# A change to a kernel

A Trainium2 kernel in raw Bass. Each change is traced through the code before it is run; then its result is given, and at the end why.

## The inputs

The reference program's inputs, by name, type and shape:

~~~text
L0_attn_x: float32 [2, 1024, 128]
L0_attn_Wq: float32 [128, 128]
L0_attn_bq: float32 [128]
L0_attn_Wk: float32 [128, 128]
L0_attn_bk: float32 [128]
L0_attn_Wv: float32 [128, 128]
L0_attn_bv: float32 [128]
L0_attn_Wm: float32 [128, 128]
L0_attn_bm: float32 [128]
L0_ffn_Wg: float32 [16, 128]
L0_ffn_We_gate: float32 [16, 64, 128]
L0_ffn_We_up: float32 [16, 64, 128]
L0_ffn_We_down: float32 [16, 128, 64]
L0_ffn_Ws_gate: float32 [256, 128]
L0_ffn_Ws_up: float32 [256, 128]
L0_ffn_Ws_down: float32 [128, 256]
L0_ffn_Wsg: float32 [1, 128]
~~~

## The kernel

This version passes the check below. Parts that the changes do not touch are left out, as marked.

~~~python
import concourse.bass as bass
from concourse import mybir
from contextlib import ExitStack
F32 = mybir.dt.float32
F32R = mybir.dt.float32r
BF16 = mybir.dt.bfloat16
U32 = mybir.dt.uint32
ALU = mybir.AluOpType
ACT = mybir.ActivationFunctionType
AX = mybir.AxisListType
P = 128
D = 128
B, S = 2, 1024
T = B * S
NT = T // P
CH = 512
TC = CH // P
NCH = T // CH
E, MH, SH = 16, 64, 256
EH = E * MH + SH
NF = EH // P
NR = E + 1
H, HS = 16, 8
SCALE = HS ** -0.5
NQ = 4
HQ = H // NQ
TB = S // P
CB = S // CH
ROWS = 9 * HS
SHIFT = ROWS
VC = HS + 1
EPS = 1e-5
BIG = -1e30
HALF0 = [(0, h, i, 0) for i in range(TC) for h in range(HQ)]
HALF1 = [(1, h, i, p) for i in range(TC) for h in range(HQ) for p in range(2)]
OLD = 5
TURNS = HALF0[:OLD] + ["max1"] + HALF0[OLD:] + HALF1[:2] + ["max0"] + HALF1[2:]
NTURN = len(TURNS)
UNITS = [(cc, j) for cc in range(CB) for j in range(TC * (cc + 1))]
NU = len(UNITS)
NN = B * NQ
def unit_shape(cc, j):
    q0 = max(CH * cc, P * j)
    return q0, CH * (cc + 1) - q0, P * j >= CH * cc
def turn_no(N, k):
    if N == NN:
        return NN * NTURN - 1
    return N * NTURN + k - (1 if N or k > OLD else 0)
def turns_at():
    def cost(turn):
        half, h, i, piece = (0, 0, 0, 0) if isinstance(turn, str) else turn
        return 150 + (CH if half > piece else (i + 1) * P)
# ... lines 53 to 65 left out
TURNS_AT = turns_at()
EARLY = TURNS.index(HALF0[-1]) + 1
NPB = 3
G_BANK, U_BANKS, C_BANKS, Y_BANK, FRONT_BANK, SIDE_BANK = 0, (1, 2), (3, 4), 5, 6, 7
O_BANK, A_BANKS, ST_BANKS = 0, (1, 2, 3, 4), (5, 6, 7)
FRONT_BANK2 = 3
EARLY_KS = [k for k in range(EARLY) if k != OLD]
EARLY_TURNS = len(EARLY_KS)
def bank_of(a):
    return FRONT_BANK if a < EARLY_TURNS else A_BANKS[a % len(A_BANKS)]
def macaron(nc, x_in, w_gate, w_up, w_down, w_route, Wq, bq, Wk, bk, Wv, bv, Wm, bm, out):
    ctx = ExitStack()
    with ctx:
        def sb(name, shape, dt=F32):
            return ctx.enter_context(nc.sbuf_tensor(name, shape, dt))
        def sem(name):
            return ctx.enter_context(nc.semaphore(name))
# ... lines 83 to 149 left out
        qf = [v[:, 0:2 * CH].rearrange("p (s t) -> p s t", s=2) for v in spare]
        qr = [v[:, 2 * CH:4 * CH].rearrange("p (s t) -> p s t", s=2) for v in spare]
        qp = [v[:, 4 * CH:7 * CH].bitcast(BF16).rearrange("p (s a t) -> p s a t", s=2, a=3) for v in spare]
        ps = ctx.enter_context(nc.psum_tensor("ps", [P, 8, CH], F32))
        parts = nc.dram_tensor("parts", [B, CB, NQ, 2, 3, HS, HQ, CH], BF16, kind="Internal").ap()
# ... lines 155 to 170 left out
        vstep = sem("vstep")
        out_stored = sem("out_stored")
        FFN_SEMS = ("ve_ready", "pow_done", "xn_ready", "xT_psum", "xTh_ready", "xTl_ready", "lgT_psum", "lgT_ready",
# ... lines 174 to 182 left out
        qf_ready, part0_ready = sem("qf_ready"), sem("part0_ready")
        rest_ready = sem("rest_ready")
        part1_ready, part2_ready = sem("part1_ready"), sem("part2_ready")
        v_ready = sem("v_ready")
        parts_stored = sem("parts_stored")
# ... lines 188 to 191 left out
        o_ready = sem("o_ready")
        ot_psum, at_done = sem("ot_psum"), sem("at_done")
        atT_psum, atT_ready = sem("atT_psum"), sem("atT_ready")
        mo_psum, xa_added = sem("mo_psum"), sem("xa_added")
        blk = ctx.enter_context(nc.Block())
        def ge(eng, s, v):
            if v > 0:
                eng.wait_ge(s, v)
        def xs(c):
            return x[:, c * TC:(c + 1) * TC, :]
# ... lines 202 to 220 left out
            def store_parts(k):
                sp.wait_ge(part2_ready, k + 1)
                for n in range(NQ):
                    sp.dma_start(parts[k // CB, k % CB, n, :, :, :, :, :].rearrange("s a d h t -> (d h) (s a) t"),
                                 qp[k % 2][n * HQ * HS:(n + 1) * HQ * HS, :, :, :].rearrange("p s a t -> p (s a) t"))\
                        .then_inc(parts_stored, 16)
            def load_stack(b, n, chunks):
                for c in chunks:
                    def stacked(w, a0, a1):
                        return parts[b, c, n, w, a0:a1, :, :, :].rearrange("a d h t -> (a d) (h t)")
                    sp.dma_start(Ks[0:ROWS, n, c, :, :].rearrange("r h t -> r (h t)"),
                                 stacked(1, 0, 3).unsqueeze(0).broadcast_to([3, 3 * HS, HQ * CH])).then_inc(stack_loaded[n], 16)
                    for a in range(3):
                        sp.dma_start(Qs[a * 3 * HS:(a + 1) * 3 * HS, n, c, :, :].rearrange("r h t -> r (h t)"),
                                     stacked(0, a, a + 1).unsqueeze(0).broadcast_to([3, HS, HQ * CH])).then_inc(stack_loaded[n], 16)
                    if b and c == 0:
                        sp.dma_start(Qs[SHIFT:SHIFT + 2, n, :, :, :].rearrange("a c h t -> a (c h) t"),
                                     pads[0:2, 0, :].unsqueeze(1).broadcast_to([2, CB * HQ, CH])).then_inc(stack_loaded[n], 16)
            def load_shift(N, half):
                sp.wait_ge(a_done, (turn_no(N, TURNS.index("max0")) if half == 0 else turn_no(N + 1, OLD)) + 1)
                for part in range(2):
                    sp.dma_start(Qs[SHIFT + part:SHIFT + part + 1, N % NQ, half, :, :].rearrange("a h t -> a (h t)"),
                                 srow[:, half, part, :]).then_inc(shift_loaded[half], 16)
# ... lines 244 to 264 left out
                sp.wait_ge(ffn_sems[1]["y_added"], c + 1)
# ... lines 266 to 268 left out
        def _(pool):
            done = [0]
            def step(ins):
                done[0] += 1
                ins.then_inc(const_step, 1)
                pool.wait_ge(const_step, done[0])
            def inv_sqrt(k, ready, done, n):
                pool.wait_ge(ready, n + 1)
                pool.tensor_tensor(rstd[:, k, :], ve[:, k, :], neg_half[:], ALU.pow).then_inc(done, 1)
            def front(s, c):
                inv_sqrt(0, s["ve_ready"], s["pow_done"], c)
            def side(c):
                inv_sqrt(1, ve2_ready, pow2_done, c)
# ... lines 282 to 290 left out
            pool.memset(pads[:, 0, :], 0.0)
            pool.memset(pads[:, 1, :], 1.0).then_inc(pads_done, 1)
            step(pool.memset(sel[:], 0.0))
            routed = sel[:, 0:E * MH // P, :].rearrange("r f (s m) -> r f s m", m=MH)
            shared = sel[:, E * MH // P:NF, :]
            for part in range(3):
                pool.affine_select(out=routed, in_=routed, compare_op=ALU.not_equal, fill=1.0, base=-NR * part,
                                   pattern=[[-P // MH, E * MH // P], [-1, P // MH], [0, MH]], channel_multiplier=1)
                step(pool.affine_select(out=shared, in_=shared, compare_op=ALU.not_equal, fill=1.0,
                                        base=-NR * part - E, pattern=[[0, SH // P], [0, P]], channel_multiplier=1))
            pool.memset(ones_row[:], 1.0).then_inc(sel_done, 1)
            pool.wait_ge(high_parts, 4)
            pool.tensor_tensor(wdl[:], wd_in, wdh[:].bitcast(F32), ALU.subtract).then_inc(wdl_ready, 1)
            def low_h(s, g):
                if g < 0:
                    return
                pool.wait_ge(s["hh_ready"], g + 1)
                pool.tensor_tensor(hl[:, g % 2, :], hid_h[:, g % 2, :], hh[:, g % 2, :].bitcast(F32), ALU.subtract)\
                    .then_inc(s["hl_ready"], 1)
            for c in range(NCH):
                for f in range(NF):
                    low_h(s, c * NF + f - 2)
                    if f == 0 and c + 1 < NCH:
                        front(s, c + 1)
                    if c and f == 5:
                        side(c - 1)
                    if c == 0 and f == 3:
                        pool.memset(Vs[:], 1.0).then_inc(vpads_done, 1)
                    if c == 0 and f == 6:
                        step(pool.memset(mask[:], 0.0))
                        last = mask[:, CH - P:CH]
                        pool.affine_select(out=last, in_=last, compare_op=ALU.is_ge, fill=BIG, base=0,
                                           pattern=[[-1, P]], channel_multiplier=1).then_inc(mask_done, 1)
            low_h(s, NCH * NF - 2)
            low_h(s, NCH * NF - 1)
            side(NCH - 1)
            for U in range(NN * NU):
                cc, j = UNITS[U % NU]
                if unit_shape(cc, j)[2]:
                    pool.wait_ge(exp_done, (U + 1) * HQ)
                    v = pr[:, U % NPB, :, 0:P]
                    pool.affine_select(out=v, in_=v, compare_op=ALU.is_ge, fill=0.0, base=0,
# ... lines 333 to 344 left out
        def _(act):
            class Ffn:
                def __init__(self, s):
                    self.s = s
                def silu(self, c, f):
                    s, g = self.s, c * NF + f
                    act.wait_ge(s["g_psum"], g + 1)
                    ge(act, s["su_done"], g - 1)
                    act.activation(sg[:, f % 2, :], ps[:, G_BANK, :], ACT.Silu).then_inc(s["sg_ready"], 1)
                def evac_xT(self, c, bank=FRONT_BANK):
                    act.wait_ge(self.s["xT_psum"], c + 1)
                    act.activation(xTh[:, c % 2, :], ps[:, bank, :], ACT.Copy).then_inc(self.s["xTh_ready"], 1)
                def evac_lgT(self, c, bank=FRONT_BANK):
                    act.wait_ge(self.s["lgT_psum"], c + 1)
                    act.activation(lgT[:], ps[0:NR, bank, :], ACT.Copy).then_inc(self.s["lgT_ready"], 1)
                def tanh(self, c):
                    act.wait_ge(self.s["dz_ready"], c + 1)
                    act.activation(th[:], dz[:], ACT.Tanh, scale=0.5).then_inc(self.s["th_ready"], 1)
                def evac_cT(self, c, bank=FRONT_BANK):
                    act.wait_ge(self.s["cT_psum"], c + 1)
                    act.activation(cT[:, c % 2, :], ps[0:3 * NR, bank, 0:CH // 2].bitcast(BF16), ACT.Copy)\
                        .then_inc(self.s["cT_ready"], 1)
                def high_h(self, g):
                    if g < 0:
                        return
                    act.wait_ge(self.s["h_ready"], g + 1)
                    ge(act, self.s["h_used"], g - 1)
                    act.activation(hh[:, g % 2, :], hid_h[:, g % 2, :], ACT.Copy).then_inc(self.s["hh_ready"], 1)
                def evac_y(self, c):
                    act.wait_ge(self.s["h_used"], (c + 1) * NF)
                    ge(act, self.s["yb_psum"], c)
                    act.activation(yT, ps[:, Y_BANK, :], ACT.Copy).then_inc(self.s["yT_ready"], 1)
                def run(self, before):
                    for c in range(NCH):
                        for f in range(NF):
                            if c and f == 0:
                                self.evac_cT(c)
                            if c and f == 3:
                                self.evac_y(c - 1)
                            if c + 1 < NCH:
                                if f == 3:
                                    self.evac_xT(c + 1)
                                if f == 5:
                                    self.evac_lgT(c + 1)
                            before(c, f)
                            if c or f:
                                self.silu(c, f)
                            self.high_h(c * NF + f - 2)
                            if f == 7 and c + 1 < NCH:
                                self.tanh(c + 1)
                    self.high_h(NCH * NF - 2)
                    self.high_h(NCH * NF - 1)
                    self.evac_y(NCH - 1)
            def evac_xTa(k, bank=SIDE_BANK):
                act.wait_ge(xTa_psum, k + 1)
                ge(act, v_psum, k)
                act.activation(xTa[:], ps[:, bank, :], ACT.Copy).then_inc(xTa_ready, 1)
            def evac_qk(k, s):
                act.wait_ge(qk_psum, 2 * k + s + 1)
                ge(act, part2_ready, k)
                ge(act, parts_stored, k * NQ * 16)
                bias, scale = (bqs[:, 0:1], SCALE) if s == 0 else (bqk[:, 1:2], 1.0)
                act.activation(qf[k % 2][:, s, :], ps[:, SIDE_BANK, :], ACT.Identity, bias=bias, scale=scale).then_inc(qf_ready, 1)
                act.wait_ge(qf_ready, 2 * k + s + 1)
                act.activation(qp[k % 2][:, s, 0, :], qf[k % 2][:, s, :], ACT.Copy).then_inc(part0_ready, 1)
            def part1(k):
                act.wait_ge(rest_ready, k + 1)
                act.activation(qp[k % 2][:, :, 1, :], qr[k % 2], ACT.Copy).then_inc(part1_ready, 1)
            def side0(c, f):
                if f == 9 and c >= 1:
                    evac_xTa(c - 1)
                if c >= 2:
                    if f == 0:
                        evac_qk(c - 2, 0)
                    if f == 1:
                        evac_qk(c - 2, 1)
                    if f == 3:
                        part1(c - 2)
            def evac_o(K):
                N, cc = K // 2, K % 2
                act.wait_ge(pv_done, N * NU + (TC if cc == 0 else NU))
                if K == 0:
                    act.wait_ge(parts_stored, NCH * NQ * 16)
                act.activation(oT[:, N // NQ, N % NQ, cc * CH:(cc + 1) * CH], ps[:, O_BANK, :], ACT.Copy)\
                    .then_inc(o_ready, 1)
            def evac_atT(k, bank):
                act.wait_ge(atT_psum, k + 1)
                ge(act, mo_psum, k)
                act.activation(atT[:], ps[:, bank, :], ACT.Copy).then_inc(atT_ready, 1)
            def side1(c, f):
                if f == 7 and c < CB:
                    evac_atT(CB + c, SIDE_BANK)
            def high(w, src, loaded):
                act.wait_ge(loaded, 16)
                act.activation(w, src, ACT.Copy).then_inc(high_parts, 1)
# ... lines 440 to 449 left out
            act.wait_ge(attn_w_loaded, 8 * 16)
            act.mul(bqs[:], bqk[:, 0:1], SCALE).then_inc(bqs_ready, 1)
            act.wait_ge(bqs_ready, 1)
            first.run(side0)
            evac_qk(NCH - 2, 0)
            evac_qk(NCH - 2, 1)
            part1(NCH - 2)
            evac_xTa(NCH - 1, FRONT_BANK)
            evac_qk(NCH - 1, 0)
            evac_qk(NCH - 1, 1)
            part1(NCH - 1)
            second = Ffn(ffn_sems[1])
            for U in range(NN * NU):
                N, u = U // NU, U % NU
# ... lines 464 to 483 left out
            evac_o(2 * NN - 1)
            second.silu(0, 0)
            second.evac_cT(0, FRONT_BANK2)
            second.run(side1)
        @blk.tensor
        def _(pe):
            class Ffn:
                def __init__(self, s):
                    self.s = s
                def product(self, dst, high, low, c):
                    pe.matmul(dst, high, xTh[:, c % 2, :], start=True, stop=False)
                    pe.matmul(dst, high, xTl[:, c % 2, :], start=False, stop=False)
                    return pe.matmul(dst, low, xTh[:, c % 2, :], start=False, stop=True)
                def turn_x(self, c, bank=FRONT_BANK):
                    pe.wait_ge(self.s["xn_ready"], c + 1)
                    for t in range(TC):
                        ins = pe.transpose(ps[:, bank, t * P:(t + 1) * P], xn[:, 0, t, :], ident[:])
                    ins.then_inc(self.s["xT_psum"], 1)
                def logits(self, c, bank=FRONT_BANK):
                    pe.wait_ge(self.s["xTl_ready"], c + 1)
                    self.product(ps[0:NR, bank, :], wrh[:], wrl[:], c).then_inc(self.s["lgT_psum"], 1)
                def turn_logits(self, c, bank=FRONT_BANK):
                    pe.wait_ge(self.s["lgT_ready"], c + 1)
                    for t in range(TC):
                        ins = pe.transpose(ps[:, bank, t * NR:(t + 1) * NR], lgT[:, t * P:(t + 1) * P], ident[0:NR, 0:NR])
                    ins.then_inc(self.s["lg_psum"], 1)
                def turn_weights(self, c, bank=FRONT_BANK):
                    pe.wait_ge(self.s["cp_ready"], c + 1)
                    for t in range(TC):
                        ins = pe.transpose(ps[0:3 * NR, bank, 0:CH // 2].bitcast(BF16)[:, t * P:(t + 1) * P],
                                           cp[:, t, :, :].rearrange("p a r -> p (a r)"), identb[:])
                    ins.then_inc(self.s["cT_psum"], 1)
                def up(self, c, f):
                    s, g = self.s, c * NF + f
                    ge(pe, s["sg_ready"], g)
                    self.product(ps[:, G_BANK, :], wgh[:, f, :], wgl[:, f, :], c).then_inc(s["g_psum"], 1)
                    ge(pe, s["su_done"], g - 1)
                    self.product(ps[:, U_BANKS[f % 2], :], wuh[:, f, :], wul[:, f, :], c).then_inc(s["u_psum"], 1)
                def weights(self, c, f):
                    s, g = self.s, c * NF + f
                    if f == 0:
                        pe.wait_ge(s["cT_ready"], c + 1)
                    ge(pe, s["h_ready"], g - 1)
                    pe.matmul(ps[:, C_BANKS[f % 2], :], sel[:, f, :], cT[:, c % 2, :], start=True, stop=True)\
                        .then_inc(s["c_psum"], 1)
                def down(self, g):
                    if g < 0:
                        return
                    c, f = divmod(g, NF)
                    if g == 0:
                        pe.wait_ge(wdl_ready, 1)
                    pe.wait_ge(self.s["hh_ready"], g + 1)
                    if f == 0:
                        ge(pe, self.s["yT_ready"], c)
                    y, high = ps[:, Y_BANK, :], hh[:, f % 2, :]
                    pe.matmul(y, wdh[:, f, :], high, start=f == 0, stop=False)
                    pe.matmul(y, wdl[:, f, :], high, start=False, stop=False)
                    pe.wait_ge(self.s["hl_ready"], g + 1)
                    pe.matmul(y, wdh[:, f, :], hl[:, f % 2, :], start=False, stop=f == NF - 1).then_inc(self.s["h_used"], 1)
                def turn_y(self, c, bank=SIDE_BANK):
                    pe.wait_ge(self.s["yT_ready"], c + 1)
                    for t in range(TC):
                        ins = pe.transpose(ps[:, bank, t * P:(t + 1) * P], yT[:, t * P:(t + 1) * P], ident[:])
                    ins.then_inc(self.s["yb_psum"], 1)
                def run(self, early, after):
                    for c in range(NCH):
                        for f in range(NF):
                            early(c, f, 0)
                            if c or f:
                                self.up(c, f)
                            early(c, f, 1)
                            self.weights(c, f)
                            self.down(c * NF + f - 3)
                            if c + 1 < NCH:
                                if f == 2:
                                    self.turn_x(c + 1)
                                if f == 4:
                                    self.logits(c + 1)
                                if f == 5:
                                    self.turn_logits(c + 1)
                                if f == 9:
                                    self.turn_weights(c + 1)
                            after(c, f)
                    self.down(NCH * NF - 3)
                    self.down(NCH * NF - 2)
                    self.down(NCH * NF - 1)
            first, second = Ffn(ffn_sems[0]), Ffn(ffn_sems[1])
            def turn_xa(k, bank=SIDE_BANK):
                pe.wait_ge(xn2_ready, k + 1)
                for t in range(TC):
                    ins = pe.transpose(ps[:, bank, t * P:(t + 1) * P], xn[:, 1, t, :], ident[:])
                ins.then_inc(xTa_psum, 1)
            def project_qk(k, s):
                if s == 0:
                    pe.wait_ge(xTa_ready, k + 1)
                else:
                    pe.wait_ge(qf_ready, 2 * k + 1)
                pe.matmul(ps[:, SIDE_BANK, :], (wq, wk)[s][:], xTa[:], start=True, stop=True).then_inc(qk_psum, 1)
            def project_v(k):
                pe.wait_ge(qf_ready, 2 * k + 2)
                for t in range(TC):
                    ins = pe.matmul(ps[:, SIDE_BANK, t * P:(t + 1) * P], xTa[:, t * P:(t + 1) * P], wv[:],
                                    start=True, stop=True)
                ins.then_inc(v_psum, 1)
            def side0(c, f):
                if c >= 2:
                    if f == 0:
                        project_qk(c - 2, 1)
                    if f == 1:
                        project_v(c - 2)
                if c >= 1:
                    if f == 4:
                        ge(pe, v_ready, c - 1)
                        first.turn_y(c - 1)
                    if f == 8:
                        turn_xa(c - 1)
                    if f == 9:
                        project_qk(c - 1, 0)
            def a_turn(N, k):
                n, a = N % NQ, turn_no(N, k)
                if k == 0:
                    pe.wait_ge(stack_loaded[n], (4 if N == 0 else 8 if N < NQ else 17) * 16)
                    if N == 0:
                        pe.wait_ge(pads_loaded, 2 * 16)
                if N == 0 and k == EARLY:
                    pe.wait_ge(stack_loaded[0], 8 * 16)
                bank, turn = bank_of(a), TURNS[k]
                ge(pe, a_done, a if a < EARLY_TURNS else max(EARLY_TURNS, a - len(A_BANKS) + 1))
                if turn == "max0" or turn == "max1":
                    if turn == "max0":
                        half, M = 0, N
                        pe.wait_ge(a_done, turn_no(N, TURNS.index(HALF0[-1])) + 1)
                    else:
                        half, M = 1, N - 1
                        pe.wait_ge(max1_ready, M + 1)
                    pe.transpose(ps[0:HQ * TC, bank, 0:P],
                                 mmx[:, M % 2, half, :, :].rearrange("p h i -> p (h i)"), ident[:]).then_inc(a_psum, 1)
                    return
                half, h, i, piece = turn
                w = CH if half > piece else (i + 1) * P
                pe.matmul(ps[:, bank, 0:w], Qs[:, n, half, h, i * P:(i + 1) * P], Ks[:, n, piece, h, 0:w],
                          start=True, stop=True).then_inc(a_psum, 1)
            def early(c, f, half):
                if c == NCH - 1 and 2 * f < EARLY_TURNS:
                    if f == half == 0:
                        pe.wait_ge(first.s["cT_ready"], NCH)
                    a_turn(0, EARLY_KS[2 * f + half])
            def scores_t(U, h):
                N, (cc, j) = U // NU, UNITS[U % NU]
                n, i = N % NQ, U * HQ + h
                ge(pe, exp_done, i - 2)
                if h == 0 and j == 0:
                    pe.wait_ge(shift_loaded[cc], (N + 1) * 2 * 16)
                w = unit_shape(cc, j)[1]
                pe.matmul(ps[:, ST_BANKS[i % 3], 0:w],
                          Ks[:, n, j // TC, h, (j % TC) * P:(j % TC + 1) * P],
                          Qs[:, n, cc, h, CH - w:CH], start=True, stop=True).then_inc(st_psum, 1)
            def pv(U):
# ... lines 642 to 652 left out
                ins.then_inc(pv_done, 1)
            def turn_o(k, i, bank):
                for n in range(NQ):
                    t0 = (k % CB) * CH + i * P
                    ins = pe.transpose(ps[:, bank, n * P:(n + 1) * P], oT[:, k // CB, n, t0:t0 + P], ident[:])
                ins.then_inc(ot_psum, 1)
            def turn_at(k, bank):
                pe.wait_ge(at_done, (k + 1) * TC)
                for t in range(TC):
                    ins = pe.transpose(ps[:, bank, t * P:(t + 1) * P], at[:, t, :], ident[:])
                ins.then_inc(atT_psum, 1)
            def project_out(k, bank):
                pe.wait_ge(atT_ready, k + 1)
                for t in range(TC):
                    v = ps[:, bank, t * P:(t + 1) * P]
                    pe.matmul(v, atT[:, t * P:(t + 1) * P], wm[:], start=True, stop=False)
                    ins = pe.matmul(v, ones_row[:], bmr[:], start=False, stop=True)
                ins.then_inc(mo_psum, 1)
            def side1(c, f):
                k = CB + c
                if c < CB:
                    if f < TC:
                        if f == 0:
                            pe.wait_ge(o_ready, 2 * NN)
                            ge(pe, xa_added, k if c else 0)
                        else:
                            pe.wait_ge(at_done, k * TC + f)
                        turn_o(k, f, SIDE_BANK)
                    if f == 6:
                        ge(pe, second.s["y_added"], c)
                        turn_at(k, SIDE_BANK)
                    if f == 8:
                        project_out(k, SIDE_BANK)
                if c and f == 4:
                    if c < CB:
                        pe.wait_ge(at_done, (k + 1) * TC)
                    else:
                        pe.wait_ge(xa_added, NCH)
                    second.turn_y(c - 1)
            pe.wait_ge(ident_done, 1)
            first.turn_x(0)
            pe.wait_ge(wrl_ready, 1)
# ... lines 695 to 758 left out
        def _(dve):
            steps = [0]
            def step(ins):
                steps[0] += 1
                ins.then_inc(vstep, 1)
                dve.wait_ge(vstep, steps[0])
            def statistics(k, c, ready):
                for t in range(TC):
                    ins = dve.bn_stats(st[:, k, t, :], x[:, c * TC + t, :])
                step(ins)
                for t in range(TC):
                    ins = dve.bn_aggr(mv[:, k, t, :], st[:, k, t, :])
                step(ins)
                dve.tensor_scalar(ve[:, k, :], mv[:, k, :, 1], EPS, None, ALU.add).then_inc(ready, 1)
            def normalise_x(k, c, done, xn_ready):
                dve.wait_ge(done, c + 1)
                for t in range(TC):
                    ins = dve.tensor_scalar(xn[:, k, t, :], x[:, c * TC + t, :], mv[:, k, t, 0:1], rstd[:, k, t:t + 1],
                                            ALU.subtract, ALU.mult)
                ins.then_inc(xn_ready, 1)
            class Ffn:
                def __init__(self, s):
                    self.s = s
                def stats(self, c):
                    statistics(0, c, self.s["ve_ready"])
                def norm(self, c):
                    ge(dve, self.s["xT_psum"], c)
                    normalise_x(0, c, self.s["pow_done"], self.s["xn_ready"])
                def low_xT(self, c, bank=FRONT_BANK):
                    dve.wait_ge(self.s["xTh_ready"], c + 1)
                    dve.tensor_tensor(xTl[:, c % 2, :], ps[:, bank, :], xTh[:, c % 2, :].bitcast(F32), ALU.subtract)\
                        .then_inc(self.s["xTl_ready"], 1)
                def route(self, c, bank=FRONT_BANK):
                    s = self.s
                    dve.wait_ge(s["lg_psum"], c + 1)
                    dve.tensor_copy(lg[:], ps[:, bank, 0:TC * NR].rearrange("p (t r) -> p t r", r=NR)).then_inc(s["lg_read"], 1)
                    dve.wait_ge(s["lg_read"], c + 1)
                    for t in range(TC):
                        ins = dve.max(mx8[:, t, :], lg[:, t, 0:E])
                    step(ins)
                    dve.tensor_tensor(dz[:, 0, :], mx8[:, :, 1], mx8[:, :, 0], ALU.subtract)
                    dve.tensor_copy(dz[:, 1, :], lg[:, :, E]).then_inc(s["dz_ready"], 1)
                def experts(self, c):
                    for t in range(TC):
                        ins = dve.max_index(ix8[:, t, :], mx8[:, t, :], lg[:, t, 0:E])
                    step(ins)
                    step(dve.tensor_copy(ixf[:], ix8[:, :, 0:2]))
                    numbers = iota_e[:].unsqueeze(1).broadcast_to([P, TC, E])
                    dve.tensor_tensor(e1[:], numbers, ixf[:, :, 0:1].broadcast_to([P, TC, E]), ALU.is_equal)
                    step(dve.tensor_tensor(e2[:], numbers, ixf[:, :, 1:2].broadcast_to([P, TC, E]), ALU.is_equal))
                def weigh(self, c):
                    s = self.s
                    dve.wait_ge(s["th_ready"], c + 1)
                    step(dve.tensor_scalar(rw[:, 0:2, :], th[:], 1.0, 0.25, ALU.add, ALU.mult))
                    dve.tensor_copy(cf[:, :, E], rw[:, 1, :])
                    step(dve.tensor_scalar(rw[:, 2, :], rw[:, 0, :], -1.0, 0.5, ALU.mult, ALU.add))
                    dve.tensor_tensor(e1[:], e1[:], rw[:, 2, :].unsqueeze(2).broadcast_to([P, TC, E]), ALU.mult)
                    step(dve.tensor_tensor(e2[:], e2[:], rw[:, 0, :].unsqueeze(2).broadcast_to([P, TC, E]), ALU.mult))
                    step(dve.tensor_tensor(cf[:, :, 0:E], e1[:], e2[:], ALU.add))
                    ge(dve, s["cT_psum"], c)
                    step(dve.tensor_copy(cp[:, :, 0, :], cf[:]))
                    step(dve.tensor_tensor(cr[:], cf[:], cp[:, :, 0, :], ALU.subtract))
                    step(dve.tensor_copy(cp[:, :, 1, :], cr[:]))
                    dve.tensor_tensor(cp[:, :, 2, :], cr[:], cp[:, :, 1, :], ALU.subtract).then_inc(s["cp_ready"], 1)
                def times_u(self, g):
                    s, f = self.s, g % NF
                    dve.wait_ge(s["sg_ready"], g + 1)
                    dve.wait_ge(s["u_psum"], g + 1)
                    ge(dve, s["h_ready"], g - 2)
                    dve.tensor_tensor(su[:, g % 3, :], ps[:, U_BANKS[f % 2], :], sg[:, f % 2, :], ALU.mult).then_inc(s["su_done"], 1)
                def times_c(self, g):
                    if g < 0:
                        return
                    s, f = self.s, g % NF
                    dve.wait_ge(s["su_done"], g + 1)
                    dve.wait_ge(s["c_psum"], g + 1)
                    ge(dve, s["hl_ready"], g - 1)
                    dve.tensor_tensor(hid_h[:, f % 2, :], ps[:, C_BANKS[f % 2], :], su[:, g % 3, :], ALU.mult).then_inc(s["h_ready"], 1)
                def add_y(self, c, bank=SIDE_BANK):
                    dve.wait_ge(self.s["yb_psum"], c + 1)
                    dve.tensor_tensor(xs(c), ps[:, bank, :].rearrange("p (t d) -> p t d", d=D), xs(c), ALU.add)\
                        .then_inc(self.s["y_added"], 1)
                def run(self, early, after):
                    for c in range(NCH):
                        for f in range(NF):
                            early(c, f, 0)
                            self.times_u(c * NF + f)
                            if c and f == 5:
                                self.add_y(c - 1)
                            early(c, f, 1)
                            self.times_c(c * NF + f - 1)
                            if c + 1 < NCH:
                                if f == 0:
                                    self.stats(c + 1)
                                if f == 1:
                                    self.norm(c + 1)
                                if f == 3:
                                    self.low_xT(c + 1)
                                if f == 6:
                                    self.route(c + 1)
                                if f == 7:
                                    self.experts(c + 1)
                                if f == 8:
                                    self.weigh(c + 1)
                            after(c, f)
                    self.times_c(NCH * NF - 1)
            first, second = Ffn(ffn_sems[0]), Ffn(ffn_sems[1])
            def stats_a(k):
                dve.wait_ge(first.s["y_added"], k + 1)
                statistics(1, k, ve2_ready)
            def norm_a(k):
                ge(dve, xTa_psum, k)
                normalise_x(1, k, pow2_done, xn2_ready)
            def rest(k):
                dve.wait_ge(part0_ready, 2 * k + 2)
                dve.tensor_tensor(qr[k % 2], qf[k % 2], qp[k % 2][:, :, 0, :], ALU.subtract).then_inc(rest_ready, 1)
            def add_v(k):
                dve.wait_ge(v_psum, k + 1)
                j = (k % CB) * TC
                if k == 0:
                    dve.wait_ge(vpads_done, 1)
                dve.tensor_tensor(Vs[:, k // CB, j:j + TC, :, 0:HS],
                                  ps[:, SIDE_BANK, :].rearrange("p (t h d) -> p t h d", h=H, d=HS),
                                  bvb[:].rearrange("p (h d) -> p h d", d=HS).unsqueeze(1).broadcast_to([P, TC, H, HS]),
                                  ALU.add).then_inc(v_ready, 1)
            def part2(k):
                dve.wait_ge(part1_ready, k + 1)
                dve.tensor_tensor(qp[k % 2][:, :, 2, :], qr[k % 2], qp[k % 2][:, :, 1, :], ALU.subtract).then_inc(part2_ready, 1)
            def side0(c, f):
                if c >= 1:
                    if f == 5:
                        stats_a(c - 1)
                    if f == 7:
                        norm_a(c - 1)
                if c >= 2:
                    if f == 2:
                        rest(c - 2)
                    if f == 3:
                        add_v(c - 2)
                    if f == 4:
                        part2(c - 2)
            def early(c, f, half):
                if c == NCH - 1 and 2 * f < EARLY_TURNS:
                    a_turn(0, EARLY_KS[2 * f + half])
            def a_turn(N, k):
                a = turn_no(N, k)
                dve.wait_ge(a_psum, a + 1)
                bank, turn = bank_of(a), TURNS[k]
                if turn == "max0" or turn == "max1":
                    half = int(turn[3])
                    ge(dve, shift_loaded[half], (N - half) * 2 * 16)
                    step(dve.tensor_scalar(srow[:, half, 0, :], ps[0:HQ * TC, bank, 0:P], -1.0, None, ALU.mult))
                    dve.scalar_tensor_tensor(out=srow[:, half, 1, :], in0=ps[0:HQ * TC, bank, 0:P], scalar=-1.0,
                                             in1=srow[:, half, 0, :], op0=ALU.mult, op1=ALU.subtract).then_inc(a_done, 1)
                    return
                half, h, i, piece = turn
                dst = m2[:, N % 2, h, i, piece:piece + 1] if half else mmx[:, N % 2, 0, h, i:i + 1]
                if half > piece:
                    dve.reduce_max(dst, ps[:, bank, :], AX.X).then_inc(a_done, 1)
                else:
                    w = (i + 1) * P
                    dve.tensor_tensor_reduce(out=ps[:, bank, 0:w], in0=ps[:, bank, 0:w], in1=mask[:, CH - w:CH], scale=1.0,
                                             scalar=-3e38, op0=ALU.add, op1=ALU.max, accum_out=dst).then_inc(a_done, 1)
                if k == NTURN - 1:
                    dve.wait_ge(a_done, a + 1)
                    dve.tensor_tensor(mmx[:, N % 2, 1, :, :], m2[:, N % 2, :, :, 0], m2[:, N % 2, :, :, 1],
                                      ALU.max).then_inc(max1_ready, 1)
            def normalise(k, i, bank):
                dve.wait_ge(ot_psum, k * TC + i + 1)
                heads = ps[:, bank, :].rearrange("p (h v) -> p h v", v=32)
                step(dve.reciprocal(rec[:, i, :], heads[:, :, HS]))
                if i == 0:
                    ge(dve, atT_psum, k)
                dve.tensor_tensor(at[:, i, :].rearrange("p (h d) -> p h d", d=HS), heads[:, :, 0:HS],
                                  rec[:, i, :].unsqueeze(2).broadcast_to([P, H, HS]), ALU.mult).then_inc(at_done, 1)
            def add_out(k, bank):
                dve.wait_ge(mo_psum, k + 1)
                dve.tensor_tensor(xs(k), ps[:, bank, :].rearrange("p (t d) -> p t d", d=D), xs(k), ALU.add).then_inc(xa_added, 1)
            def side1(c, f):
                if c < CB:
                    if 1 <= f <= TC:
                        normalise(CB + c, f - 1, SIDE_BANK)
                    if f == 9:
                        add_out(CB + c, SIDE_BANK)
                        dve.wait_ge(xa_added, CB + c + 1)
            def low(n, w, src, high):
                dve.wait_ge(high_parts, n)
                dve.tensor_tensor(w, src, high.bitcast(F32), ALU.subtract).then_inc(low_parts, 1)
            dve.wait_ge(x_first_loaded, 16)
            first.stats(0)
            first.norm(0)
            dve.wait_ge(high_parts, 1)
            dve.tensor_tensor(wrl[:], wr_in, wrh[:].bitcast(F32), ALU.subtract).then_inc(wrl_ready, 1)
            first.low_xT(0)
            low(2, wgl[:], wg_in, wgh[:])
# ... lines 954 to 956 left out
            first.experts(0)
            first.weigh(0)
            dve.wait_ge(x_rest_loaded, 16)
            dve.wait_ge(attn_w_loaded, 8 * 16)
            first.run(early, side0)
            for k in range(EARLY, NTURN):
                a_turn(0, k)
                if k == EARLY + 3:
                    rest(NCH - 2)
                if k == EARLY + 4:
                    first.add_y(NCH - 1, FRONT_BANK)
                    stats_a(NCH - 1)
                if k == EARLY + 6:
                    part2(NCH - 2)
                if k == EARLY + 8:
                    norm_a(NCH - 1)
                if k == EARLY + 9:
                    add_v(NCH - 2)
                if k == EARLY + 20:
                    rest(NCH - 1)
                if k == EARLY + 22:
                    add_v(NCH - 1)
                if k == EARLY + 24:
                    part2(NCH - 1)
            for N in range(1, NN):
                for k in range(NTURN):
                    a_turn(N, k)
# ... lines 984 to 986 left out
            add_out(0, A_BANKS[1])
            dve.wait_ge(xa_added, 1)
            for i in range(TC):
                normalise(1, i, A_BANKS[i])
# ... lines 991 to 993 left out
            add_out(1, A_BANKS[1])
            dve.wait_ge(xa_added, 2)
            second.route(0, FRONT_BANK2)
            second.experts(0)
            second.weigh(0)
            second.run(lambda c, f, half: None, side1)
            second.add_y(NCH - 1)
_OUT = ("out_dram", (B, S, D))
def kernel(**inputs):
# ... lines 1003 to 1021 left out
    args = [nc.dram_tensor(n, v.shape, mybir.dt.from_np(v.dtype), kind="ExternalInput").ap() for n, v in arrays.items()]
    args.append(nc.dram_tensor(_OUT[0], (T, D), F32, kind="ExternalOutput").ap())
# ... lines 1024 to 1027 left out
~~~

## The check

Each version is built for the chip and then run in the instruction-level simulator with its race detector on. The run must end, and the outputs must be finite and agree with the reference within bounds. A version can fail by a data race, a semaphore race, a deadlock, NaN or inf, wrong values, a read of memory that it has not written, or a refusal by the build. The simulator fills memory that was never written with NaN and refuses most reads of bytes that still belong to an earlier tile.

## Change 1, to the kernel above

~~~diff
--- before.py
+++ after.py
@@ -71,6 +71,7 @@
 FRONT_BANK2 = 3
 EARLY_KS = [k for k in range(EARLY) if k != OLD]
 EARLY_TURNS = len(EARLY_KS)
+SECOND_Y = {(CB, 0): 0, (CB, 4): 1, (NCH - 1, 4): 2}
 def bank_of(a):
     return FRONT_BANK if a < EARLY_TURNS else A_BANKS[a % len(A_BANKS)]
 def macaron(nc, x_in, w_gate, w_up, w_down, w_route, Wq, bq, Wk, bk, Wv, bv, Wm, bm, out):
@@ -312,7 +313,7 @@
                     low_h(s, c * NF + f - 2)
                     if f == 0 and c + 1 < NCH:
                         front(s, c + 1)
-                    if c and f == 5:
+                    if c and f == 6:
                         side(c - 1)
                     if c == 0 and f == 3:
                         pool.memset(Vs[:], 1.0).then_inc(vpads_done, 1)
@@ -323,7 +324,17 @@
                                            pattern=[[-1, P]], channel_multiplier=1).then_inc(mask_done, 1)
             low_h(s, NCH * NF - 2)
             low_h(s, NCH * NF - 1)
+            def rest(k):
+                pool.wait_ge(part0_ready, 2 * k + 2)
+                pool.tensor_tensor(qr[k % 2], qf[k % 2], qp[k % 2][:, :, 0, :], ALU.subtract).then_inc(rest_ready, 1)
+            def part2(k):
+                pool.wait_ge(part1_ready, k + 1)
+                pool.tensor_tensor(qp[k % 2][:, :, 2, :], qr[k % 2], qp[k % 2][:, :, 1, :], ALU.subtract).then_inc(part2_ready, 1)
+            rest(NCH - 2)
             side(NCH - 1)
+            part2(NCH - 2)
+            rest(NCH - 1)
+            part2(NCH - 1)
             for U in range(NN * NU):
                 cc, j = UNITS[U % NU]
                 if unit_shape(cc, j)[2]:
@@ -374,11 +385,9 @@
                     act.wait_ge(self.s["h_used"], (c + 1) * NF)
                     ge(act, self.s["yb_psum"], c)
                     act.activation(yT, ps[:, Y_BANK, :], ACT.Copy).then_inc(self.s["yT_ready"], 1)
-                def run(self, before):
+                def run(self, before, after):
                     for c in range(NCH):
                         for f in range(NF):
-                            if c and f == 0:
-                                self.evac_cT(c)
                             if c and f == 3:
                                 self.evac_y(c - 1)
                             if c + 1 < NCH:
@@ -389,7 +398,10 @@
                             before(c, f)
                             if c or f:
                                 self.silu(c, f)
+                            if c and f == 0:
+                                self.evac_cT(c)
                             self.high_h(c * NF + f - 2)
+                            after(c, f)
                             if f == 7 and c + 1 < NCH:
                                 self.tanh(c + 1)
                     self.high_h(NCH * NF - 2)
@@ -401,11 +413,12 @@
                 act.activation(xTa[:], ps[:, bank, :], ACT.Copy).then_inc(xTa_ready, 1)
             def evac_qk(k, s):
                 act.wait_ge(qk_psum, 2 * k + s + 1)
-                ge(act, part2_ready, k)
-                ge(act, parts_stored, k * NQ * 16)
+                ge(act, part2_ready, k - 1)
                 bias, scale = (bqs[:, 0:1], SCALE) if s == 0 else (bqk[:, 1:2], 1.0)
                 act.activation(qf[k % 2][:, s, :], ps[:, SIDE_BANK, :], ACT.Identity, bias=bias, scale=scale).then_inc(qf_ready, 1)
+            def part0(k, s):
                 act.wait_ge(qf_ready, 2 * k + s + 1)
+                ge(act, parts_stored, (k - 1) * NQ * 16)
                 act.activation(qp[k % 2][:, s, 0, :], qf[k % 2][:, s, :], ACT.Copy).then_inc(part0_ready, 1)
             def part1(k):
                 act.wait_ge(rest_ready, k + 1)
@@ -418,6 +431,12 @@
                         evac_qk(c - 2, 0)
                     if f == 1:
                         evac_qk(c - 2, 1)
+            def side0_after(c, f):
+                if c >= 2:
+                    if f == 0:
+                        part0(c - 2, 0)
+                    if f == 1:
+                        part0(c - 2, 1)
                     if f == 3:
                         part1(c - 2)
             def evac_o(K):
@@ -450,13 +469,17 @@
             act.wait_ge(attn_w_loaded, 8 * 16)
             act.mul(bqs[:], bqk[:, 0:1], SCALE).then_inc(bqs_ready, 1)
             act.wait_ge(bqs_ready, 1)
-            first.run(side0)
+            first.run(side0, side0_after)
             evac_qk(NCH - 2, 0)
+            part0(NCH - 2, 0)
             evac_qk(NCH - 2, 1)
+            part0(NCH - 2, 1)
             part1(NCH - 2)
             evac_xTa(NCH - 1, FRONT_BANK)
             evac_qk(NCH - 1, 0)
+            part0(NCH - 1, 0)
             evac_qk(NCH - 1, 1)
+            part0(NCH - 1, 1)
             part1(NCH - 1)
             second = Ffn(ffn_sems[1])
             for U in range(NN * NU):
@@ -484,7 +507,7 @@
             evac_o(2 * NN - 1)
             second.silu(0, 0)
             second.evac_cT(0, FRONT_BANK2)
-            second.run(side1)
+            second.run(side1, lambda c, f: None)
         @blk.tensor
         def _(pe):
             class Ffn:
@@ -513,10 +536,11 @@
                         ins = pe.transpose(ps[0:3 * NR, bank, 0:CH // 2].bitcast(BF16)[:, t * P:(t + 1) * P],
                                            cp[:, t, :, :].rearrange("p a r -> p (a r)"), identb[:])
                     ins.then_inc(self.s["cT_psum"], 1)
-                def up(self, c, f):
+                def up(self, c, f, between=lambda: None):
                     s, g = self.s, c * NF + f
                     ge(pe, s["sg_ready"], g)
                     self.product(ps[:, G_BANK, :], wgh[:, f, :], wgl[:, f, :], c).then_inc(s["g_psum"], 1)
+                    between()
                     ge(pe, s["su_done"], g - 1)
                     self.product(ps[:, U_BANKS[f % 2], :], wuh[:, f, :], wul[:, f, :], c).then_inc(s["u_psum"], 1)
                 def weights(self, c, f):
@@ -549,7 +573,9 @@
                     for c in range(NCH):
                         for f in range(NF):
                             early(c, f, 0)
-                            if c or f:
+                            if c and f == 0:
+                                self.up(c, f, lambda: self.turn_weights(c))
+                            elif c or f:
                                 self.up(c, f)
                             early(c, f, 1)
                             self.weights(c, f)
@@ -561,8 +587,6 @@
                                     self.logits(c + 1)
                                 if f == 5:
                                     self.turn_logits(c + 1)
-                                if f == 9:
-                                    self.turn_weights(c + 1)
                             after(c, f)
                     self.down(NCH * NF - 3)
                     self.down(NCH * NF - 2)
@@ -624,10 +648,8 @@
                 pe.matmul(ps[:, bank, 0:w], Qs[:, n, half, h, i * P:(i + 1) * P], Ks[:, n, piece, h, 0:w],
                           start=True, stop=True).then_inc(a_psum, 1)
             def early(c, f, half):
-                if c == NCH - 1 and 2 * f < EARLY_TURNS:
-                    if f == half == 0:
-                        pe.wait_ge(first.s["cT_ready"], NCH)
-                    a_turn(0, EARLY_KS[2 * f + half])
+                if c == NCH - 1 and 1 <= f <= EARLY_TURNS // 2:
+                    a_turn(0, EARLY_KS[2 * (f - 1) + half])
             def scores_t(U, h):
                 N, (cc, j) = U // NU, UNITS[U % NU]
                 n, i = N % NQ, U * HQ + h
@@ -671,24 +693,23 @@
             def side1(c, f):
                 k = CB + c
                 if c < CB:
-                    if f < TC:
-                        if f == 0:
-                            pe.wait_ge(o_ready, 2 * NN)
-                            ge(pe, xa_added, k if c else 0)
-                        else:
-                            pe.wait_ge(at_done, k * TC + f)
-                        turn_o(k, f, SIDE_BANK)
+                    if f == 0:
+                        pe.wait_ge(o_ready, 2 * NN)
+                        ge(pe, xa_added, k if c else 0)
+                        turn_o(k, 0, SIDE_BANK)
+                        turn_o(k, 1, FRONT_BANK)
+                    if f in (2, 4):
+                        pe.wait_ge(at_done, k * TC + f - 1)
+                        turn_o(k, 1 + f // 2, SIDE_BANK)
                     if f == 6:
-                        ge(pe, second.s["y_added"], c)
                         turn_at(k, SIDE_BANK)
                     if f == 8:
                         project_out(k, SIDE_BANK)
-                if c and f == 4:
-                    if c < CB:
-                        pe.wait_ge(at_done, (k + 1) * TC)
-                    else:
+                if (c, f) in SECOND_Y:
+                    if c == CB:
                         pe.wait_ge(xa_added, NCH)
-                    second.turn_y(c - 1)
+                    ge(pe, second.s["y_added"], SECOND_Y[c, f])
+                    second.turn_y(SECOND_Y[c, f])
             pe.wait_ge(ident_done, 1)
             first.turn_x(0)
             pe.wait_ge(wrl_ready, 1)
@@ -843,15 +864,9 @@
                         for f in range(NF):
                             early(c, f, 0)
                             self.times_u(c * NF + f)
-                            if c and f == 5:
-                                self.add_y(c - 1)
                             early(c, f, 1)
                             self.times_c(c * NF + f - 1)
                             if c + 1 < NCH:
-                                if f == 0:
-                                    self.stats(c + 1)
-                                if f == 1:
-                                    self.norm(c + 1)
                                 if f == 3:
                                     self.low_xT(c + 1)
                                 if f == 6:
@@ -861,6 +876,10 @@
                                 if f == 8:
                                     self.weigh(c + 1)
                             after(c, f)
+                            if f == 1 and c + 1 < NCH:
+                                self.norm(c + 1)
+                            if f == 9 and c + 2 < NCH:
+                                self.stats(c + 2)
                     self.times_c(NCH * NF - 1)
             first, second = Ffn(ffn_sems[0]), Ffn(ffn_sems[1])
             def stats_a(k):
@@ -887,6 +906,7 @@
             def side0(c, f):
                 if c >= 1:
                     if f == 5:
+                        first.add_y(c - 1)
                         stats_a(c - 1)
                     if f == 7:
                         norm_a(c - 1)
@@ -898,8 +918,8 @@
                     if f == 4:
                         part2(c - 2)
             def early(c, f, half):
-                if c == NCH - 1 and 2 * f < EARLY_TURNS:
-                    a_turn(0, EARLY_KS[2 * f + half])
+                if c == NCH - 1 and 1 <= f <= EARLY_TURNS // 2:
+                    a_turn(0, EARLY_KS[2 * (f - 1) + half])
             def a_turn(N, k):
                 a = turn_no(N, k)
                 dve.wait_ge(a_psum, a + 1)
@@ -936,11 +956,16 @@
                 dve.tensor_tensor(xs(k), ps[:, bank, :].rearrange("p (t d) -> p t d", d=D), xs(k), ALU.add).then_inc(xa_added, 1)
             def side1(c, f):
                 if c < CB:
-                    if 1 <= f <= TC:
-                        normalise(CB + c, f - 1, SIDE_BANK)
+                    if f == 1:
+                        normalise(CB + c, 0, SIDE_BANK)
+                        normalise(CB + c, 1, FRONT_BANK)
+                    if f in (3, 5):
+                        normalise(CB + c, (f + 1) // 2, SIDE_BANK)
                     if f == 9:
                         add_out(CB + c, SIDE_BANK)
                         dve.wait_ge(xa_added, CB + c + 1)
+                if (c, f - 1) in SECOND_Y:
+                    second.add_y(SECOND_Y[c, f - 1])
             def low(n, w, src, high):
                 dve.wait_ge(high_parts, n)
                 dve.tensor_tensor(w, src, high.bitcast(F32), ALU.subtract).then_inc(low_parts, 1)
@@ -957,27 +982,19 @@
             first.experts(0)
             first.weigh(0)
             dve.wait_ge(x_rest_loaded, 16)
+            first.stats(1)
             dve.wait_ge(attn_w_loaded, 8 * 16)
             first.run(early, side0)
             for k in range(EARLY, NTURN):
                 a_turn(0, k)
-                if k == EARLY + 3:
-                    rest(NCH - 2)
                 if k == EARLY + 4:
                     first.add_y(NCH - 1, FRONT_BANK)
                     stats_a(NCH - 1)
-                if k == EARLY + 6:
-                    part2(NCH - 2)
                 if k == EARLY + 8:
                     norm_a(NCH - 1)
-                if k == EARLY + 9:
                     add_v(NCH - 2)
-                if k == EARLY + 20:
-                    rest(NCH - 1)
                 if k == EARLY + 22:
                     add_v(NCH - 1)
-                if k == EARLY + 24:
-                    part2(NCH - 1)
             for N in range(1, NN):
                 for k in range(NTURN):
                     a_turn(N, k)
@@ -995,6 +1012,7 @@
             dve.wait_ge(xa_added, 2)
             second.route(0, FRONT_BANK2)
             second.experts(0)
+            second.stats(1)
             second.weigh(0)
             second.run(lambda c, f, half: None, side1)
             second.add_y(NCH - 1)
~~~

### Trace

1. The hunks, in order.
 - `SECOND_Y` = {(2,0):0, (2,4):1, (3,4):2}, since CB = 2 and NCH = 4.
 - Pool: `side(c-1)` moves from f=5 to f=6. After the FFN loop come `rest(2)`, `side(3)`, `part2(2)`, `rest(3)`, `part2(3)`.
 - Act: `evac_cT` moves behind `silu(c,0)`. `evac_qk` is split into `evac_qk` and `part0` with looser waits (`part2_ready >= k-1`, `parts_stored >= (k-1)*64`). `run` gains `after`.
 - PE: `turn_weights(c)` moves from f=9 of chunk c-1 to between g and u of (c,0). `early` shifts by one f. `side1` uses FRONT_BANK for `turn_o(k,1)`. `turn_y` is rescheduled.
 - DVE: `add_y`, `stats` and `norm` move; `rest` and `part2` for k=2,3 leave; `side1` and `early` change.

2. Sizes. HALF0 has 16 entries and OLD = 5, so "max1" sits at index 5. EARLY = 17 and EARLY_KS has 16 entries. The old condition `2*f < 16` gives f=0..7; the new one, `1 <= f <= 8`, gives indices 0..15. NF = (1024+256)/128 = 10, so f=8 exists. PE and DVE agree.

3. FRONT_BANK (6) in chunk 3: does `turn_weights(3)` at (3,0) precede the early turns? On PE it sits inside `up(3,0)`, and turns start at f=1. The first turn writes bank 6 while Act's `evac_cT(3)` reads it. The removed wait was `cT_ready >= NCH`. `weights(3,0)` executes `pe.wait_ge(s["cT_ready"], c + 1)` with c=3, before `early(3,1,0)`. That closes it.

4. Cycle at (c,0): PE g product, `turn_weights` waits `cp_ready >= c+1`, then u. DVE's `weigh(c)` runs at f=8 of chunk c-1, before `times_u(c*10)`. It needs `th_ready`, from Act `tanh(c)` at f=7 of c-1. Act then does `silu(c,0)`, needing only g_psum, then `evac_cT(c)`, needing cT_psum. PE's `weights(c,0)` waits for cT_ready. No loop. `weigh` waits `cT_psum >= c-1+...`: `ge(cT_psum, c)` for chunk c needs transposes 0..c-1, issued at (c-1,0). Fine.
 Bank 6 between `turn_logits(c)` at f=5 and `turn_weights(c)`: cp_ready follows DVE's `route` read. `turn_x(c+1)` at f=2 follows `weights(c,0)`, which waited for cT. Closed.

5. The cT buffer alternates by c%2. `evac_cT(c)` overwrites what `weights(c-2,·)` read; Act's g_psum wait at (c,0) is behind those on PE. For c=1 the first `evac_cT(0)` lies outside `run` and uses the other slot.

6. `stats`/`norm` on DVE. `stats(1)` now precedes `first.run`; it needs `x_rest_loaded`, awaited just above. `stats(c+2)` runs at f=9 of c, `norm(c+1)` at f=1. mv[:,0] has one slot: `norm(c+1)` at f=1 reads it before `stats(c+2)` at f=9 writes it, with `xn_ready` in between and DVE semaphore steps later. ve: Pool reads it in `front(c+1)` at (c,0), waiting ve_ready ≥ c+2.
 - `stats(c+2)` writes ve after `norm(c+1)` waited `pow_done >= c+2`; Pool has read it.
 - rstd[:,0] is written by Pool's `front(c+2)` at (c+1,0), waiting ve_ready ≥ c+3, which follows `norm(c+1)` on DVE. DVE's `bn_stats` steps stand between: `step` waits. The final norm op is many instructions earlier, and PE's `xn_ready` chain through xT feeds `low_xT(c+1)` at f=3, whose xTh_ready wait proves norm complete. Closed.
 - The second FFN: x chunk 1 must be final before `second.stats(1)`. `dve.wait_ge(xa_added, 2)` precedes it.

7. `second.stats(c+2)` at (c,9): c=0 reads x chunk 2. In `run`, `after(c,f)` comes first: `side1(0,9)` does `add_out(2)` then waits `xa_added >= 3`; `stats(2)` follows. c=1: `add_out(3)`, wait 4, then `stats(3)`. Good. `second.norm(0)`, `stats(0)` and `front(s, 0)` for the second FFN are in left-out lines and not altered. Is mv from `stats(1)` written after `norm(0)` read it? `low_xT(0)`/`route(0)` have already waited on chains through xT. Closed. Pool's first second-FFN `front(s,1)` at (0,0) waits ve_ready ≥ 2, now earlier. Pool writes rstd slot 0 after `norm(0)`, by DVE order plus that same chain.

8. `first.add_y(c-1)` moves from between `times_u` and `early` to `side0` at f=5, after `times_c`. PE `turn_y(c-1)` is in `after(c,4)` with SIDE_BANK. `add_y` must precede `turn_xa` at f=8, which waits xn2_ready, itself behind norm_a and add_y. Chunk c-1=3 is done in the tail. `add_y(c-1)` writes x chunk c-1; `stats(c+1..)` read other chunks. `stats_a` waits y_added. Pool's `side(c-1)` at f=6 waits ve2_ready from DVE (c,5); Pool's `low_h` for g-2 at (c,6) concerns (c,4). `times_c(c,4)` is issued at DVE (c,5) before `side0`. No loop: DVE `norm_a` at f=7 needs pow2_done, and Pool gets there after `low_h(c,4)`, which needs hh_ready from Act `high_h` at (c,6). Act at (c,6) first does `silu(c,6)`, needing g_psum(c,6). PE (c,6) `up` g waits sg_ready(c,5), then u waits su_done(c,4). All are available before DVE (c,7)'s `norm_a`. Closed.

9. The qk split, one k per chunk for k=0,1, then k=2,3 in the tail. `evac_qk(k)` writes qf[k%2]; its last readers are `rest(k-2)` and `part0(k-2)`. part2_ready ≥ k-1 means part2(k-2) complete, hence rest(k-2) complete. `part0` writes qp[k%2], last read by `store_parts(k-2)`; `parts_stored >= (k-1)*64` is all stores through k-2. With k stores issued concurrently, could stores of k-1 fill the count? `store_parts(k-1)` waits only part2_ready ≥ k. For k=2: part0(2) waits 64, while stores 0 (4×16) and store 1 both increment parts_stored. DMA increments of store 1 can be in flight beside store 0, so 64 can be met by 48 of store 0 plus 16 of store 1. This is the case the Trainium skill's DMA page warns of: two DMAs in flight sharing one semaphore.

10. Question: can store 1 start before store 0 is complete? SP issues `store_parts(0)`, later `store_parts(1)`. The intervening SP lines (244 to 264) are left out; the printed `store_parts` holds only `sp.wait_ge(part2_ready, k + 1)`. Formerly `evac_qk(1)` waited `parts_stored >= 64` before producing part 1, so store 1 was caused after store 0 had landed; and the target equalled everything issued. Now `part0(1)` waits `ge(act, parts_stored, 0)`, that is nothing. part2(1) therefore does not depend on store 0. Any wait between the stores would have to lie in unseen SP lines. On the printed lines the increments of stores 0 and 1 are unordered, and the wait at 64 can be met by different increments. The later wait at 128 for k=3 has the same shape with store 2, since part2(2) needs only 64.

11. Tail checks. Pool `rest(2)` waits part0_ready ≥ 6 from Act's tail; Act needs qk_psum from PE. Pool `side(3)` waits ve2_ready from DVE at EARLY+4; DVE `norm_a(3)` at EARLY+8 needs it. Act's `part1(2)` waits on Pool's `rest(2)`, which is earlier in Pool's queue. `part2(2)` follows `side(3)`, which needs `add_y(3)`; that needs `evac_y(3)`, done in `first.run`. No circular wait. All Pool operands are SBUF.

12. `side1` banks. `turn_o(k,1,FRONT_BANK)` at (c,0): for c=1 it comes after `turn_weights` in `run`, and `weights(1,0)` waited cT_ready. For c=0, FRONT_BANK2 carries chunk 0. DVE normalises at f=1; `turn_x(c+1)` writes bank 6 at f=2 in `run`, before `after(c,2)`'s `at_done` wait. Its xn_ready wait is produced by DVE `norm(c+1)`, now after `after(c,1)`, hence after normalise(...,1). Its at_done increment may complete separately, but `reciprocal`/multiply precede norm in order and norm waits little. That ordering by DVE queue is strict FIFO. SIDE_BANK waits at_done k*4+1 at f=2, but `normalise(k,1)` on another bank is later; harmless.

13. `turn_y(0)` at (2,0) waits xa_added ≥ 4; `add_y(0)` at (2,1). `turn_y(1)` at (2,4) needs yT_ready ≥ 2, Act's f=3 of c=2. Act `evac_y(1)` waits yb_psum ≥ 1, met at (2,0). On `yT_ready`, PE `down(1,0)` waits only for ≥ 1. Act's `evac_y(1)` precedes nothing that PE (2,0) needs. Closed.

14. Weighing: the schedule rearrangements close, while relaxing `parts_stored` leaves a count that increments of two unordered stores can meet. No certain deadlock or value fault was found, so a semaphore race on `parts_stored` is the forecast; the remaining doubt is whether an unseen SP line orders the stores.

Verdict before the run: it fails with a semaphore race (chance of passing: 27 in 100).

### Result

The version passed the check.

## Why change 1 passed

A near version failed with a data race:

~~~text
PsumBankConflict: PSUM bank conflict (core 0): DVE READ(ps) and the earlier PE WRITE(ps) both use PSUM bank 6, partitions 0-31, and nothing orders them: the earlier instruction is PE instruction #1788 and engine DVE is only synchronized with PE instructions through #1776.
Prior Instruction I-5175 :  PE Matmult out=[dt.float32@ps_set+3456:[[4096, 128], [1, 128]]] in=[dt.float32@ident_set:[[128, 128], [1, 128]], dt.float32@xn_set+384:[[1024, 128], [1, 128]]] start_tensor_calc=True stop_tensor_calc=True is_transpose=True tile_size=(128, 128) tile_position=(0, 0)  update:S[xT_psum1]++1
[cut]
~~~

From that version to this one:

~~~diff
--- before.py
+++ after.py
@@ -700,5 +700,5 @@
                         turn_o(k, 1, FRONT_BANK)
                     if f in (2, 4):
-                        pe.wait_ge(at_done, k * TC + f // 2)
+                        pe.wait_ge(at_done, k * TC + f - 1)
                         turn_o(k, 1 + f // 2, SIDE_BANK)
                     if f == 6:
@@ -868,6 +868,4 @@
                             self.times_c(c * NF + f - 1)
                             if c + 1 < NCH:
-                                if f == 1:
-                                    self.norm(c + 1)
                                 if f == 3:
                                     self.low_xT(c + 1)
@@ -879,4 +877,6 @@
                                     self.weigh(c + 1)
                             after(c, f)
+                            if f == 1 and c + 1 < NCH:
+                                self.norm(c + 1)
                             if f == 9 and c + 2 < NCH:
                                 self.stats(c + 2)
~~~

The easiest place to break is bank 6 in the second FFN. `turn_o(k, 1, FRONT_BANK)` fills it at f=0, `normalise(CB + c, 1, FRONT_BANK)` reads it at DVE f=1, and PE's `turn_x(c + 1)` rewrites it at f=2. `turn_x` runs before `after(c, 2)`, so its only printed guard is `pe.wait_ge(self.s["xn_ready"], c + 1)`.

The guard holds because `self.norm(c + 1)`, which raises `xn_ready`, now stands after `after(c, f)`, behind both `normalise` calls on DVE's in-order queue. In the near version it stood before them, so `xn_ready` could release PE before DVE had read bank 6. The message fits: I-5175 transposes `xn_set+384` into `ps_set+3456`, which is 6*512 + 384, and updates `xT_psum1`. The DVE reader is not printed; it is likely an operation of `normalise(CB + c, 1, FRONT_BANK)`.

The deciding rule, that two engines on one bank and quadrant must be ordered, comes from the message and the Trainium skill's PSUM page; the page makes a collision a hardware error. The near version's effect on a chip was not run, nor was this version there.

The trace in hindsight. Step 10 went wrong: "part2(1) therefore does not depend on store 0" was argued from Act's waits alone, and step 9's claim that 64 can be met by 48 of store 0 plus 16 of store 1 falls with it. DVE reaches `part2(1)` at (3,4) only after its early turns from (3,1). These wait on `a_psum`, and PE's turn 0 waits `stack_loaded[n]` for 4*16, the load of chunk 0 from `parts`. So store 1 follows that load. Its wait for store 0 is not printed, but a load that reads the stored bytes needs one.

The claim that part2(2) "needs only 64" is false too. Pool issues `part2(NCH - 2)` after `side(NCH - 1)`, whose `ve2_ready` comes from `stats_a(NCH - 1)` at EARLY + 4, behind the turn at EARLY, for which PE waits `stack_loaded[0]` for 8*16, the load of chunk 1. The suspected race is thus absent, given the unprinted waits of those loads, so the two unordered stores of step 14 and its forecast are wrong too.

Step 12 did find the bank 6 guard, but its "norm waits little" proves nothing; queue order does the work. It also left the f=4 wait untested: at_done k*4 + 3 covers `normalise(k, 2)` on SIDE_BANK. Step 4's "needing only g_psum" is not exact either: `silu` also waits `su_done` for g - 1, which DVE's `times_u(c*10 - 2)`, issued before `weigh(c)`, meets, so no loop arises.

To carry over. When a change loosens a DMA-semaphore wait, follow the later store's producer back through every engine queue, including the turns that wait for loads of the earlier store, before calling the increments unordered. When a bank gains a second reader, check that the signal releasing its next writer is issued after that read.
